# A change to a kernel

A Trainium2 kernel in raw Bass. Each change is traced through the code before it is run; then its result is given, and at the end why.

## The inputs

From the reference program:

~~~python
kernel_name = 'mk_gnn_ffn_d1_gnn_r32_0107b0'
~~~

The reference program's inputs, by name, type and shape:

~~~text
x: float32 [625, 256]
src: int32 [20000]
dst: int32 [20000]
L0_gnn_W0: float32 [512, 256]
L0_gnn_b0: float32 [256]
L0_gnn_W1: float32 [512, 256]
L0_gnn_b1: float32 [256]
L0_gnn_W2: float32 [512, 256]
L0_gnn_b2: float32 [256]
L0_gnn_Wf: float32 [1024, 256]
L0_gnn_bf: float32 [256]
L0_ffn_Wg: float32 [256, 8]
L0_ffn_bg: float32 [8]
L0_ffn_W1: float32 [8, 256, 512]
L0_ffn_b1: float32 [8, 512]
L0_ffn_W2: float32 [8, 512, 256]
L0_ffn_b2: float32 [8, 256]
~~~

## The kernel

This version passes the check below. Parts that the changes do not touch are left out, as marked.

~~~python
import concourse.bass as bass
from concourse import mybir
from contextlib import ExitStack
import numpy as np
NODES = 625
EDGES = 20000
D = 256
LEVELS = 3
EXPERTS = 8
HID = 512
EPS = 1e-5
# ... lines 12 to 17 stand in the diff
EP = 125
ET = EDGES // EP
EH = 2
EQ = ET // EH
# ... lines 22 to 39 left out
    return chunks_of(u)[0][0] if u < UNITS else CHUNKS
def turn_of_chunk(k):
    return 0 if k < UNROLL else 1 + (k - UNROLL) // (2 * UNROLL)
WD = 36
# ... lines 44 to 50 stand in the diff
WARM_GATE, WARM_ROUTE, WARM_GATHER = 6, 22, 14
ROUND = float(2 ** 30)
NOT_PICKED = 4096.0
MAX_TILES = (2 * NODES + EXPERTS * (P - 1)) // P
MAX_PAIRS = MAX_TILES // 2
SLOT_TILES = 2 * (MAX_PAIRS + 2)
SPARE = NODES
FIXED = -(-2 * NODES // P)
AHEAD = 5
assert FIXED % 4 == 2 and SPARE + P <= NPAD + P
def build(nc, x, src, dst, W, B, Wf, bf, Wg, bg, W1, b1, W2, b2, out):
# ... lines 62 to 68 left out
    with ctx:
        def sb(name, shape, dt, scope=ctx):
            return scope.enter_context(nc.sbuf_tensor(name, shape, dt))
        def sem(name):
            return ctx.enter_context(nc.semaphore(name))
        w1_sb = sb("w1_sb", [P, EXPERTS, KC, HID], f32)
        w2_sb = sb("w2_sb", [P, EXPERTS, HC, D], f32)
        wg_sb = sb("wg_sb", [P, KC, EXPERTS], f32)
        bg_bc = sb("bg_bc", [P, EXPERTS], f32)
        x_sb = sb("x_sb", [P, NT, D], f32)
        x1_sb = sb("x1_sb", [P, NT, D], f32)
        ident = sb("ident", [P, P], f32)
# ... lines 81 to 91 left out
        x2_rows = nc.dram_tensor("x2_rows", (NPAD + P, D), f32, kind="Internal").ap()
        count_lo = sb("count_lo", [P, P], i16)
        count_key = sb("count_key", [P, NT, max(TURN_W)], i16)
        gnn = ExitStack()
        z0 = sb("z0", [P, KC, NPAD], f32, gnn)
        ht_hi = sb("ht_hi", [P, KC, NPAD], f32r, gnn)
        ht_lo = sb("ht_lo", [P, KC, NPAD], f32r, gnn)
        hot_lo = sb("hot_lo", [EP, RING, P, CT], bf16, gnn)
        hot_key = sb("hot_key", [EP, RING * KSLOT], bf16, gnn)
        key_tables = sb("key_tables", [P, NT * sum(TURN_W) * CT], i16, gnn)
        diag = sb("diag", [P, NT, P], f32, gnn)
# ... lines 103 to 120 stand in the diff
        ys_lo = sb("ys_lo", [P, NT, D], f32r, gnn)
        xn = x1_sb
        src_nat = sb("src_nat", [EQ, EH, EP], i32, gnn)
        dst_nat = sb("dst_nat", [EQ, EH, EP], i32, gnn)
# ... lines 125 to 145 left out
        b2_bc = sb("b2_bc", [P, EXPERTS, D], f32, ffn)
        xc_t = sb("xc_t", [P, KC, NPAD], f32, ffn)
# ... lines 148 to 189 left out
        x2_f = sb("x2_f", [P, NT, D], f32, ffn)
        xg = sb("xg", [P, FIXED + 2, D], f32, ffn)
# ... lines 192 to 198 left out
        y_sb = sb("y_sb", [P, 4, D], f32, ffn)
        ffn.close()
        bank = [ctx.enter_context(nc.psum_tensor(f"bank{i}", [P, 512], f32)) for i in range(2)]
        cnt_ps = ctx.enter_context(nc.psum_tensor("cnt_ps", [P, 1024], f32))
        bank += [cnt_ps[:, 0:512], cnt_ps[:, 512:1024]]
        bank += [ctx.enter_context(nc.psum_tensor("bank4", [P, 512], f32))]
        g_ps = [ctx.enter_context(nc.psum_tensor(f"g_ps{i}", [P, 512], f32)) for i in range(3)]
        def g_tile(t):
            return g_ps[t // 2][:, (t % 2) * D:(t % 2) * D + D]
# ... lines 208 to 211 left out
        small_in = sem("small_in")
        w_in = [sem(f"w_in{l}") for l in range(LEVELS + 1)]
        ffn_w_in = sem("ffn_w_in")
        b1_in = sem("b1_in")
        b2_in = sem("b2_in")
        consts = sem("consts")
# ... lines 218 to 225 stand in the diff
        edge_nat_done = sem("edge_nat_done")
        span_ready = sem("span_ready")
        span_ps = sem("span_ps")
        span_read = sem("span_read")
# ... lines 230 to 257 left out
        xn_ready = sem("xn_ready")
# ... lines 259 to 271 left out
        cnt_read = sem("cnt_read")
        rdeg_ready = sem("rdeg_ready")
        b0_in = sem("b0_in")
        ut_hi_done = sem("ut_hi_done")
# ... lines 276 to 281 stand in the diff
        x1_ready = sem("x1_ready")
        sum_ps = sem("sum_ps")
        xc_t_ps = sem("xc_t_ps")
        xc_t_ready = sem("xc_t_ready")
# ... lines 286 to 311 left out
        all_scattered = sem("all_scattered")
        block = ctx.enter_context(nc.Block())
        x_rows = x[0:(NT - 1) * P, :].rearrange("(t p) d -> p t d", p=P)
        HALVES = [(0, 3 * P), (3 * P, NPAD)]
# ... lines 316 to 330 stand in the diff
        def gather_ps(h):
            return (bank[0], g_ps[1])[h][:, 0:D].rearrange("p (k s) -> p k s", k=KC)
        def pairs(eng):
            return eng.value_load(pairs_i[0:1, 0:1], min_val=1, max_val=MAX_PAIRS - FIXED // 2)
        def odd_tile(eng):
            return eng.value_load(pairs_i[0:1, 1:2], min_val=0, max_val=1)
        def experts_of(kind, a, b):
            _, ids = nc.values_load_multi_w_load_instructions(
# ... lines 339 to 341 left out
        def xc_bank(t):
            return (bank[0], bank[1], g_ps[0], g_ps[1], bank[0])[t][:, 0:D]
        def up_bank(s):
            return (bank[1], g_ps[0])[s % 2]
        def expert_of(eng, s):
            return eng.value_load(owner_i[0:1, ds(s, 1)], min_val=0, max_val=EXPERTS - 1)
        def pane(k):
            return (bank[0], bank[1], g_ps[1], g_ps[2])[k % PANES][:, 0:NT * TURN_W[turn_of_chunk(k)]]
# ... lines 350 to 362 left out
        def gen_pane(c):
            return bank[c % 2][:, 0:NT * WD].rearrange("p (n w) -> p n w", n=NT)
# ... lines 365 to 368 left out
        def gen_start(eng, c):
            return eng.value_load(gen_base_i[0:1, ds(c, 1)], min_val=0, max_val=NPAD)
        def edge_cols(a):
            return bank[3 + a][0:EP, 0:ET].rearrange("p (j q) -> p q j", j=EH)
        def span_cols(a):
            return (bank[2], g_ps[0])[a][:, 0:EQ]
        @block.sync
        def _(sp):
            def load_weights(l):
                if l < LEVELS:
                    sp.dma_start(w_stage[:, 0:2, :, :],
                                 W[l].rearrange("(h k p) d -> p h k d", h=2, k=KC)).then_inc(w_in[l], 16)
                sp.dma_start(w_stage[:, 2, :, :],
                             Wf[l * D:(l + 1) * D, :].rearrange("(k p) d -> p k d", k=KC)).then_inc(w_in[l], 16)
            sp.dma_start(dst_nat[:], dst.rearrange("(q j e) -> q j e", j=EH, e=EP)).then_inc(dst_in, 16)
            sp.dma_start(src_nat[:], src.rearrange("(q j e) -> q j e", j=EH, e=EP)).then_inc(src_in, 16)
            sp.wait_ge(x_zeroed, 1)
# ... lines 386 to 395 stand in the diff
            sp.dma_start(bg_bc[:], bg.partition_broadcast(P)).then_inc(ffn_w_in, 16)
            for e in range(EXPERTS):
                sp.dma_start(w1_sb[:, e, :, :], W1[e].rearrange("(k p) h -> p k h", k=KC)).then_inc(ffn_w_in, 16)
                sp.dma_start(w2_sb[:, e, :, :], W2[e].rearrange("(k p) d -> p k d", k=HC)).then_inc(ffn_w_in, 16)
            for l in range(1, LEVELS + 1):
                sp.wait_ge(w_split, l)
                load_weights(l)
                if l == 2:
                    sp.wait_ge(g_added, 1)
                    sp.wait_ge(ut_ready, 4)
                    sp.wait_ge(consts, 9)
                    for e in range(EXPERTS):
                        sp.dma_start(b1_bc[:, e, :], b1[e].partition_broadcast(P)).then_inc(b1_in, 16)
                    sp.dma_start(b2_bc[:], b2.rearrange("e d -> (e d)").partition_broadcast(P)
                                 .rearrange("p (e d) -> p e d", e=EXPERTS)).then_inc(b2_in, 16)
            sp.wait_ge(x1_ready, NT)
            sp.dma_start(out[0:(NT - 1) * P, :].rearrange("(t p) d -> p t d", p=P), x1_sb[:, 0:NT - 1, :])\
                .then_inc(x1_stored, 16)
            sp.dma_start(out[(NT - 1) * P:NODES, :], x1_sb[0:LAST, NT - 1, :]).then_inc(x1_stored, 16)
            sp.dma_start(out[SPARE:, :], x1_sb[:, 0, :]).then_inc(x1_stored, 16)
            sp.wait_ge(x2_f_done, NT)
            sp.dma_start(x2_rows[0:NPAD, :].rearrange("(t p) d -> p t d", p=P), x2_f[:]).then_inc(x2_stored, 16)
            sp.dma_start(x2_rows[NPAD:, :], x2_f[:, 0, :]).then_inc(x2_stored, 16)
            sp.wait_ge(experts_ready, 2)
            more = pairs(sp)
            is_odd = odd_tile(sp)
            for h in range(2):
                sp.wait_ge(x_got[h], more * 16 + 16)
            sp.wait_ge(scattered, more * 32 + is_odd * 16 + FIXED * 16)
            sp.sem_inc(all_scattered, 1)
        @block.gpsimd
        def _(pool):
            n = [0]
            def chain(ins):
                n[0] += 1
                ins.then_inc(pool_chain, 1)
                pool.wait_ge(pool_chain, n[0])
            pool.memset(x_sb[:, NT - 1, :], 0.0).then_inc(x_zeroed, 1)
            chain(pool.memset(ident[:], 0.0))
            pool.affine_select(out=ident[:], in_=ident[:], compare_op=ALU.not_equal, fill=1.0, base=0,
                               pattern=[[-1, P]], channel_multiplier=1).then_inc(consts, 1)
            pool.iota(count_lo[:], pattern=[[1, P]], base=0, channel_multiplier=0,
                      allow_small_or_imprecise_dtypes=True).then_inc(consts, 1)
# ... lines 439 to 445 stand in the diff
                last = pool.memset(limit[:, chunks_before(g * UNROLL):chunks_before((g + 1) * UNROLL)], float(w))
            last.then_inc(consts, 1)
            pool.memset(ones_bf[:], 1.0).then_inc(consts, 1)
            pool.iota(steps[:], pattern=[[WD, MAX_PASSES]], base=0, channel_multiplier=0,
                      allow_small_or_imprecise_dtypes=True).then_inc(consts, 1)
            pool.memset(a_f[:], 0.0).then_inc(a_zeroed, 1)
# ... lines 452 to 460 stand in the diff
            chain(pool.tensor_tensor(newton[:], newton[:], var_eps[:], ALU.mult))
            chain(pool.tensor_scalar(newton[:], newton[:], -0.5, 1.5, ALU.mult, ALU.add))
# ... lines 463 to 476 stand in the diff
                if l >= 2:
                    pool.wait_ge(z_done, 4 * (l - 1))
                    pool.wait_ge(g_added, l - 1)
                parts = [(2, w_stage[:, 2, :, :])]
                if l < LEVELS:
                    chain(pool.tensor_tensor(w_stage[:, 0, :, :], w_stage[:, 0, :, :], w_stage[:, 1, :, :], ALU.subtract))
                    parts = [(0, w_stage[:, 1, :, :]), (1, w_stage[:, 0, :, :]), (2, w_stage[:, 2, :, :])]
                for i, part in parts:
                    pool.tensor_copy(w_hi[:, r, :, i * D:(i + 1) * D], part).then_inc(pool_chain, 1)
                    n[0] += 1
                pool.wait_ge(pool_chain, n[0])
                for i, part in parts:
                    pool.tensor_tensor(w_lo[:, r, :, i * D:(i + 1) * D], part,
                                       w_hi[:, r, :, i * D:(i + 1) * D].bitcast(f32), ALU.subtract)\
# ... lines 491 to 496 left out
            pool.wait_ge(consts, 5)
            lo, hi = span_bc[0:1, 0, :], span_bc[0:1, 1, :]
            chain(pool.tensor_tensor(over[:], hi, limit[:], ALU.subtract))
            chain(pool.tensor_tensor(flags[:, 0:CHUNKS], over[:], lo, ALU.subtract))
# ... lines 501 to 506 stand in the diff
                      allow_small_or_imprecise_dtypes=True).then_inc(consts, 1)
            split_weights(1)
            for l in range(2, LEVELS + 1):
                split_weights(l)
# ... lines 511 to 517 left out
            pool.affine_select(out=iota_e[:], in_=iota_e[:], compare_op=ALU.is_ge, fill=-1.0, base=NODES - 1,
# ... lines 519 to 534 left out
            def scatter(b, rows):
                pool.indirect_dma_start(
                    out=out, out_offset=bass.IndirectOffsetOnAxis(ap=rows, axis=0),
                    in_=y_sb[:, b, :], in_offset=None, compute_op=ALU.add).then_inc(scattered, 16)
# ... lines 539 to 572 left out
        def _(act):
            act.wait_ge(consts, 1)
            act.activation(std[:], ident[:, 0:NT], ACT.Sqrt)
            act.activation(a_hi[:, 2:, :], ident[:, 0:1].unsqueeze(2).broadcast_to((P, NT - 2, AW)), ACT.Copy,
                           scale=0.0).then_inc(a_zeroed, 1)
            def key_table(g):
                w = TURN_W[g]
                act.copy(turn_keys(g), count_key[:, :, 0:w].unsqueeze(3).broadcast_to((P, NT, w, CT)))\
                    .then_inc(tables, 1)
            act.wait_ge(consts, 2)
            act.copy(iota_lo[:], count_lo[:].unsqueeze(2).broadcast_to((P, P, CT))).then_inc(tables, 1)
            act.wait_ge(edge_lo_done, 1)
            act.copy(edge_nat[:, 0, :, :], lo_nat[:]).then_inc(edge_nat_done, 1)
            act.wait_ge(consts, 3)
            key_table(0)
            act.wait_ge(edge_t_done, 1)
            act.copy(edge_rel[:, 0, :].rearrange("p (q j) -> p q j", j=EH), edge_cols(0)).then_inc(edge_col_done, 1)
# ... lines 590 to 592 left out
            def chunk_starts(a):
                _, starts = nc.values_load_multi_w_load_instructions(
                    base_i[0:1, a:a + 8], engines=(mybir.EngineType.Activation,), min_val=0, max_val=NODES - 1,
                    skip_runtime_bounds_check_because="the least of a chunk's node numbers, which are below NODES")
                return starts
            def write_pair(g, a, starts):
                for k in (a, a + 1):
# ... lines 600 to 602 left out
                    act.copy((a_hi, a_f)[k % 2][:, :, ds(starts[k - a], TURN_W[g])],
# ... lines 604 to 612 left out
            act.copy(edge_key[:].rearrange("p (q j) -> p q j", j=EH), edge_cols(1)).then_inc(edge_key_done, 1)
            act.wait_ge(var_ready, 1)
            act.activation(std[:], var_eps[:], ACT.Sqrt).then_inc(std_ready, 1)
            def xn_row(t):
                act.activation(xn[:, t, :], x_sb[:, t, :], ACT.Identity, bias=shift[:, t:t + 1], scale=rstd[:, t:t + 1])\
                    .then_inc(xn_ready, 1)
            def w_upper(i):
                act.copy(w_hi[:, 0, :, i * D:(i + 1) * D], w_stage[:, (1, 0, 2)[i], :, :]).then_inc(w_hi_done, 1)
            def ht_upper(i):
                (h, c) = Z_OUT[i]
                act.wait_ge(xn_t_done, i + 1)
                a, b = HALVES[h]
                act.copy(ht_hi[:, c, a:b], xn_bank(i)).then_inc(ht_hi_done, 1)
            def own0_out(i):
                cols, c = part(i)
                act.wait_ge(own0_ps, i + 1)
# ... lines 629 to 640 stand in the diff
            starts = chunk_starts(16)
            for j in range(4):
                write_pair(1, 16 + 2 * j, starts[2 * j:2 * j + 2])
                xn_row(1 + j)
# ... lines 645 to 682 left out
            def gen_write_turn(turn, g):
                for c in range(UNROLL):
# ... lines 685 to 687 left out
                    act.copy(a_f[:, :, ds(start, WD)], gen_pane(c)).then_inc(gen_written, 1)
            act.wait_ge(meta_ready, 1)
            with act.If(general(act) > 0):
                act.sem_inc(gen_written, 2)
                act.wait_ge(gen_ready, 1)
                with act.Fori(0, pass_count(act)) as v:
                    act.wait_ge(gen_base, v + 1)
                    act.sem_inc(pass_begun, 1)
# ... lines 696 to 703 stand in the diff
                    if l == 0:
                        act.wait_ge(z0_ready, i + 1)
                    else:
# ... lines 707 to 714 stand in the diff
            for i in range(NT):
                act.wait_ge(xc_t_ps, i + 1)
                act.copy(xc_t[:, :, i * P:(i + 1) * P], xc_bank(i).rearrange("p (k s) -> p k s", k=KC))\
                    .then_inc(xc_t_ready, 1)
# ... lines 719 to 721 left out
            for t in range(NT):
                act.activation(x2_f[:, t, :], x1_sb[:, t, :], ACT.Identity, bias=shift[:, t:t + 1], scale=rstd[:, t:t + 1])\
                    .then_inc(x2_f_done, 1)
            act.activation(warm[:], std[:], ACT.Gelu)
            def x_transposed(s, h):
                act.wait_ge(x_t_done, s - 1)
                act.copy(xt[:, :, h * P:(h + 1) * P], bank[0][:, 0:D].rearrange("p (k s) -> p k s", k=KC))\
# ... lines 729 to 732 left out
            def h_transposed(s):
                act.wait_ge(t_done, s + 1)
                act.copy(h_t[:], bank[2].rearrange("p (k s) -> p k s", k=HC)).then_inc(h_t_ready, 1)
            def x_gathered(h):
                act.wait_ge(gathered, h + 1)
                act.copy(xt[:, :, h * P:(h + 1) * P], gather_ps(h)).then_inc(xt_ready, 1)
# ... lines 739 to 759 left out
        def _(dve):
# ... lines 761 to 766 left out
            def chain(ins):
                mark(ins)
                wait_marked()
            dve.memset(a_hi[:, 0:2, :].bitcast(f32), 0.0).then_inc(a_zeroed, 1)
            dve.wait_ge(dst_in, 16)
            chain(dve.tensor_reduce(span[:, 0:1], dst_nat[:], AX.XY, ALU.min))
            dve.wait_ge(consts, 1)
            dve.tensor_scalar(span_diag[:, 0, :], ident[0:EQ, 0:EQ], span[:, 0:1], None, ALU.mult)\
# ... lines 775 to 784 left out
            def relative_keys(t0, c0, c1):
# ... lines 786 to 790 left out
                dve.tensor_tensor(rel, key, lo, ALU.subtract).then_inc(edge_col_done, 1)
# ... lines 792 to 797 left out
            dve.wait_ge(consts, 5)
            dve.tensor_tensor(base_i[:], span_bc[0:1, 0, :], base_floor[:], ALU.max).then_inc(base_ready, 1)
            def hot_pair(b):
# ... lines 801 to 804 left out
                dve.tensor_tensor(hot_lo[:, u % RING:u % RING + 2, :, :],
                                  iota_lo[0:EP].unsqueeze(1).broadcast_to((EP, 2, P, CT)),
                                  rel[:, 0].unsqueeze(2).broadcast_to((EP, 2, P, CT)), ALU.is_equal)
                dve.tensor_tensor(hot_keys(u, 2),
                                  turn_keys(u // UNROLL)[0:EP].rearrange("p n w i -> p (n w) i").unsqueeze(1)
                                  .broadcast_to((EP, 2, NT * w, CT)),
                                  rel[:, 1].unsqueeze(2).broadcast_to((EP, 2, NT * w, CT)), ALU.is_equal)\
# ... lines 812 to 817 left out
            chain(dve.tensor_reduce(span[:, 1:2], dst_nat[:], AX.XY, ALU.max))
            dve.tensor_scalar(span_diag[:, 1, :], ident[0:EQ, 0:EQ], span[:, 1:2], None, ALU.mult)\
# ... lines 820 to 823 left out
            for t in range(NT):
                last = dve.bn_stats(stats[:, t, :], x_sb[:, t, :])
            chain(last)
            for t in range(NT):
                last = dve.bn_aggr(mv[:, t, :], stats[:, t, :])
            chain(last)
            dve.tensor_scalar(var_eps[:], mv[:, :, 1], EPS, None, ALU.add).then_inc(var_ready, 1)
# ... lines 831 to 840 left out
            dve.tensor_tensor(w_stage[:, 0, :, :], w_stage[:, 0, :, :], w_stage[:, 1, :, :], ALU.subtract)\
# ... lines 842 to 847 left out
            for i in range(3):
                dve.wait_ge(w_hi_done, i + 1)
                last = dve.tensor_tensor(w_lo[:, 0, :, i * D:(i + 1) * D], w_stage[:, (1, 0, 2)[i], :, :],
                                         w_hi[:, 0, :, i * D:(i + 1) * D].bitcast(f32), ALU.subtract)
# ... lines 852 to 855 left out
            for i in range(4):
                (a, b), c = HALVES[Z_OUT[i][0]], Z_OUT[i][1]
                dve.wait_ge(ht_hi_done, i + 1)
                dve.tensor_tensor(ht_lo[:, c, a:b], xn_bank(i), ht_hi[:, c, a:b].bitcast(f32),
                                  ALU.subtract).then_inc(ht_ready, 1)
            dve.wait_ge(flagged, 1)
            chain(dve.tensor_reduce(meta[:], flags[:], AX.X, ALU.max))
            dve.tensor_scalar(meta_i[:], meta[:], 0.0, None, ALU.is_ge).then_inc(meta_ready, 1)
            def ys_lower(l, t):
                dve.wait_ge(ys_hi_done, l * NT + t + 1)
                if l == 0:
# ... lines 867 to 875 stand in the diff
                    dve.tensor_tensor(a_hi[:, u, COLS[h]], a_hi[:, u, COLS[h]].bitcast(f32), a_f[:, u, COLS[h]],
                                      ALU.add).then_inc(a_added, 1)
            hot_pair(13)
            hot_pair(14)
            hot_pair(15)
            ys_lower(0, 0)
            dve.wait_ge(tables, 6)
            hot_pair(16)
            ys_lower(0, 1)
            hot_pair(17)
            ys_lower(0, 2)
            add_halves(0, SPLIT_CHUNK)
            hot_pair(18)
            ys_lower(0, 3)
            hot_pair(19)
            ys_lower(0, 4)
            add_halves(1, CHUNKS)
            def gen_windows():
                dve.tensor_tensor(edge_rel[:, 1, :].rearrange("p (c i) -> p c i", i=CT),
                                  edge_key[:].rearrange("p (c i) -> p c i", i=CT),
                                  gen_span[0:EP, 0, :].unsqueeze(2).broadcast_to((EP, UNITS, CT)), ALU.subtract)
                dve.tensor_copy(gen_base_i, gen_span[0:1, 0, :]).then_inc(gen_base, 1)
            def gen_hot_turn(turn, g):
# ... lines 899 to 901 left out
                for c in range(0, UNROLL, GRING):
                    dve.wait_ge(gen_free, turn * UNROLL + (c + GRING))
                    pair = edge_turn[:, :, c * CT:(c + GRING) * CT].rearrange("p a (c i) -> p a c i", i=CT)
                    dve.tensor_tensor(hot_lo[:, 0:GRING, :, :],
                                      iota_lo[0:EP].unsqueeze(1).broadcast_to((EP, GRING, P, CT)),
                                      pair[:, 0].unsqueeze(2).broadcast_to((EP, GRING, P, CT)), ALU.is_equal)
                    dve.tensor_tensor(gen_keys(),
                                      iota_key[0:EP].unsqueeze(1).broadcast_to((EP, GRING, NT * WD, CT)),
                                      pair[:, 1].unsqueeze(2).broadcast_to((EP, GRING, NT * WD, CT)), ALU.is_equal)\
                        .then_inc(gen_hot, GRING)
                dve.wait_ge(gen_hot, turn * UNROLL + UNROLL)
            with dve.If(general(dve) > 0):
# ... lines 914 to 917 left out
                dve.wait_ge(consts, 9)
                dve.wait_ge(gen_step, 4)
                dve.tensor_tensor(gen_width, gen_span[0:1, 1, :], gen_span[0:1, 0, :], ALU.subtract).then_inc(gen_step, 1)
# ... lines 921 to 925 left out
                dve.tensor_reduce(passes, needed, AX.X, ALU.add).then_inc(gen_step, 1)
                dve.wait_ge(gen_step, 8)
                dve.memset(a_f[:], 0.0).then_inc(gen_zeroed, 1)
# ... lines 929 to 932 left out
                with dve.Fori(0, pass_count(dve)) as v:
# ... lines 934 to 937 left out
                    dve.sem_inc(pass_begun, 1)
                    with dve.Fori(0, TURNS) as g:
                        gen_hot_turn(v * TURNS + g, g)
                    dve.tensor_scalar(gen_span[:, 0, :], gen_span[:, 0, :], float(WD), float(NPAD),
# ... lines 942 to 948 stand in the diff
                dve.wait_ge(own0_ready, i + 1)
                dve.tensor_tensor(z0[:, c, cols], z0[:, c, cols], cnt_f[:, cols], ALU.mult).then_inc(own0_scaled, 1)
            def add_gathered(i):
                cols, c = part(i)
                dve.wait_ge(own0_scaled, i + 1)
                dve.wait_ge(z_done, i + 1)
                dve.tensor_tensor(z0[:, c, cols], z0[:, c, cols], z_bank(i), ALU.add).then_inc(z0_ready, 1)
            def ut_lower(l, i):
                cols, c = part(i)
                dve.wait_ge(ut_hi_done, 4 * l + i + 1)
                dve.scalar_tensor_tensor(ut_lo[:, c, cols], z0[:, c, cols] if l == 0 else z_bank(i), 0.0,
                                         ut_hi[:, c, cols].bitcast(f32), ALU.max, ALU.subtract).then_inc(ut_ready, 1)
# ... lines 961 to 963 left out
            mark(dve.tensor_tensor(diag[:], cnt_f[:].rearrange("p (t m) -> p t m", t=NT),
                                   ident[:].unsqueeze(1).broadcast_to((P, NT, P)), ALU.mult))
# ... lines 966 to 970 left out
            mark(dve.tensor_reduce(deg_col[:], diag[:], AX.X, ALU.add))
            add_gathered(3)
            ut_lower(0, 2)
            ut_lower(0, 3)
            wait_marked()
# ... lines 976 to 987 stand in the diff
            for t in range(NT):
                same_bank = [u for u in range(NT) if u // 2 == t // 2]
                dve.wait_ge(g_done, same_bank[-1] + 1)
                dve.scalar_tensor_tensor(x1_sb[:, t, :], g_tile(t), rdeg_col[:, t:t + 1], x1_sb[:, t, :],
                                         ALU.mult, ALU.add).then_inc(x1_ready, 1)
# ... lines 993 to 996 left out
            chain(last)
            for t in range(NT):
                last = dve.bn_aggr(mv[:, t, :], stats[:, t, :])
            chain(last)
            dve.tensor_scalar(var_eps[:], mv[:, :, 1], EPS, None, ALU.add).then_inc(var_ready, 1)
            tokens = (P, NT, EXPERTS)
            dve.wait_ge(sum_ps, 1)
            mark(dve.tensor_tensor(mean_sum[:], mv[:, :, 0].unsqueeze(2).broadcast_to(tokens),
                                   bank[2][:, 0:EXPERTS].unsqueeze(1).broadcast_to(tokens), ALU.mult))
            dve.wait_ge(std_ready, 2)
            chain(dve.reciprocal(rstd_half[:], std[:]))
            chain(dve.tensor_tensor(newton[:], var_eps[:], rstd_half[:], ALU.mult))
            chain(dve.tensor_tensor(std_sum[:], std[:], newton[:], ALU.add))
            mark(dve.reciprocal(rstd_half[:], std_sum[:]))
            mark(dve.scalar_tensor_tensor(bias_std[:], std_sum[:].unsqueeze(2).broadcast_to(tokens), 0.5,
                                          bg_bc[:].unsqueeze(1).broadcast_to(tokens), ALU.mult, ALU.mult))
            dve.wait_ge(score_ps, 1)
            wait_marked()
            mark(dve.tensor_tensor(score[:], bank[4][:, 0:NT * EXPERTS].rearrange("p (t e) -> p t e", t=NT), mean_sum[:],
                                   ALU.subtract))
            dve.tensor_scalar(rstd[:], rstd_half[:], 2.0, None, ALU.mult).then_inc(shift_ready, 1)
            dve.scalar_tensor_tensor(shift[:], mv[:, :, 0], -2.0, rstd_half[:], ALU.mult, ALU.mult).then_inc(shift_ready, 1)
            wait_marked()
            chain(dve.tensor_tensor(score[:], score[:], bias_std[:], ALU.add))
            for t in range(NT):
                last = dve.max(best[:, t, :], score[:, t, :])
            chain(last)
            for t in range(NT):
                last = dve.max_index(best_id[:, t, :], best[:, t, :], score[:, t, :])
            chain(last)
            dve.wait_ge(ffn_consts, 11)
            two = (P, 2, NT, EXPERTS)
            chain(dve.tensor_tensor(pick[:], iota_e[:].unsqueeze(1).broadcast_to(two),
                                    best_id[:, :, 0:2].rearrange("p t k -> p k t").unsqueeze(3).broadcast_to(two),
                                    ALU.is_equal))
            dve.tensor_tensor(both_bf[:], pick[:, 0, :, :], pick[:, 1, :, :], ALU.add).then_inc(both_ready, 1)
            dve.wait_ge(both_ready, 1)
            mark(dve.tensor_scalar(not_picked[:], both_bf[:], -NOT_PICKED, NOT_PICKED + 1.0, ALU.mult, ALU.add))
            wait_marked()
            dve.wait_ge(prefix_ps, 1)
            total = bank[4][:, 128:128 + EXPERTS]
            before = bank[4][:, 256:256 + NT * EXPERTS].rearrange("p (t e) -> p t e", t=NT)
            mark(dve.tensor_scalar(slots_up[:], total, (P - 1) / 2.0, ROUND, ALU.add, ALU.add))
            mark(dve.tensor_tensor(slot[:], before, not_picked[:], ALU.add))
            wait_marked()
            chain(dve.tensor_tensor_scan(slot_end[:, 1:], slots_up[:], round_off[:], 0.0, ALU.add, ALU.add))
            chain(dve.tensor_tensor(slot[:], slot[:], slot_end[:, 0:EXPERTS].unsqueeze(1).broadcast_to(tokens), ALU.add))
            chain(dve.tensor_reduce(place_0[:], slot[:], AX.X, ALU.min))
            def one_hot(h, place, a, b):
                dve.tensor_tensor(hot_slot[:, h, a:b, :], iota_p[:].unsqueeze(1).broadcast_to((P, b - a, P)),
                                  place[:, a:b].unsqueeze(2).broadcast_to((P, b - a, P)), ALU.is_equal)\
# ... lines 1048 to 1074 left out
            def add_b1(s, h, e):
                dve.wait_ge(up_done, s + 1)
                dve.tensor_tensor(h_pre[:, h, :], up_bank(h)[:, :], b1_bc[:, ds(e, 1), :], ALU.add).then_inc(pre_ready, 1)
            def add_b2(s, b, e):
                dve.wait_ge(down_done, s + 1)
                dve.tensor_tensor(y_sb[:, b, :], bank[3][:, 0:D], b2_bc[:, ds(e, 1), :], ALU.add).then_inc(y_ready, 1)
# ... lines 1081 to 1097 left out
            dve.tensor_tensor(row_in_tile[:].rearrange("p c k s t -> p c (k s) t"),
                              in_tile[:].rearrange("p k s t -> p (k s) t").unsqueeze(1).broadcast_to(parts_of),
                              row_part[:].unsqueeze(2).broadcast_to(parts_of), ALU.mult).then_inc(row_pairs_ready, 1)
# ... lines 1101 to 1108 left out
            dve.tensor_tensor(row_of[:], row_1[:], unused[:], ALU.add).then_inc(rows_ready, 1)
# ... lines 1110 to 1133 left out
        def _(pe):
# ... lines 1135 to 1142 left out
            pe.wait_ge(consts, 4)
# ... lines 1144 to 1151 left out
            def ys_product(l, t):
                r, cols, o = l % 2, slice(t * P, (t + 1) * P), ys_bank(l, t)
# ... lines 1154 to 1157 left out
                last.then_inc(ys_done, 1)
            def own0_product(i):
                cols, c = part(i)
# ... lines 1161 to 1165 left out
            def g_product(l, t, hi, lo, first=False):
                r, cols = l % 2, slice(t * P, (t + 1) * P)
                for k in range(KC):
                    last = exact3(g_tile(t), (hi[:, k, cols], lo[:, k, cols]),
                                  (w_hi[:, r, k, 2 * D:], w_lo[:, r, k, 2 * D:]), first and t % 2 == 0 and k == 0,
                                  l in (0, LEVELS) and k == KC - 1)
                return last
# ... lines 1173 to 1199 left out
            for i, (h, c) in enumerate(Z_OUT):
                a, b = HALVES[h]
                for t in range(a // P, b // P):
                    pe.wait_ge(xn_ready, t + 1)
                    last = pe.transpose(xn_bank(i)[:, t * P - a:(t + 1) * P - a], xn[:, t, c * P:(c + 1) * P], ident[:])
# ... lines 1205 to 1219 left out
            pe.wait_ge(ys_ready, 1)
            own0_product(1)
            pe.wait_ge(ys_ready, 2)
# ... lines 1223 to 1227 left out
            pe.wait_ge(ys_ready, 3)
# ... lines 1229 to 1232 left out
            def gen_sum_turn(turn, g):
                for c in range(UNROLL):
# ... lines 1235 to 1238 left out
                    for i in range(CT):
                        last = pe.matmul(bank[c % 2][:, 0:NT * WD], hot_lo[:, c % GRING, :, i],
                                         gen_keys()[:, c % GRING, :, i], start=i == 0, stop=False, skip_group_check=True)
                    last.then_inc(gen_free, 1)
                    pe.wait_ge(gen_written, turn * UNROLL + (c + 2))
                    pe.matmul(gen_pane(c), ident[:], a_f[:, :, ds(start, WD)], start=False, stop=True,
                              skip_group_check=True).then_inc(gen_done, 1)
            pe.wait_ge(meta_ready, 1)
            is_general = general(pe)
            with pe.If(is_general > 0):
                pe.sem_inc(gen_free, GRING)
                pe.wait_ge(gen_ready, 1)
                with pe.Fori(0, pass_count(pe)) as v:
                    pe.wait_ge(gen_base, v + 1)
                    pe.sem_inc(pass_begun, 1)
                    with pe.Fori(0, TURNS) as g:
# ... lines 1255 to 1261 stand in the diff
                    for cols in parts:
                        last = pe.matmul(cnt_ps[:, cols], ones, a_t[:, u, cols], start=u == 0, stop=u == NT - 1,
                                         skip_group_check=True)
                last.then_inc(cnt_done, 1)
            with pe.If(is_general > 0):
                degrees(ones_sq[:].bitcast(f32), a_f)
            with pe.Else():
                degrees(ones_sq[:], a_hi)
            pe.wait_ge(a_written, CHUNKS)
            def gathered_sum(i, y_parts, a_t, first):
                cols, c = part(i)
                m = slice(c * P, (c + 1) * P)
                for u in range(NT):
                    for y in y_parts:
                        step = pe.matmul(z_bank(i), y[:, u, m], a_t[:, u, cols],
# ... lines 1277 to 1295 stand in the diff
                            pe.wait_ge(cnt_read, 1)
# ... lines 1297 to 1334 stand in the diff
                if t in (0, 3):
                    pe.wait_ge(ut_ready, 4 * LEVELS - (0 if t else 2))
                g_product(LEVELS, t, ut_hi, ut_lo).then_inc(g_done, 1)
            pe.wait_ge(ffn_w_in, 16 * (2 + 2 * EXPERTS))
            for k in range(KC):
                last = pe.matmul(bank[2][:, 0:EXPERTS], ones_sq[:].bitcast(f32), wg_sb[:, k, :], start=k == 0,
                                 stop=k == KC - 1, skip_group_check=True)
            last.then_inc(sum_ps, 1)
            def x1_transposes(t):
                pe.wait_ge(x1_ready, t + 1)
                for k in range(KC):
                    last = pe.transpose(xc_bank(t)[:, k * P:(k + 1) * P], x1_sb[:, t, k * P:(k + 1) * P], ident[:])
                last.then_inc(xc_t_ps, 1)
            def gate(t):
                pe.wait_ge(xc_t_ready, t + 1)
                o = bank[4][:, t * EXPERTS:(t + 1) * EXPERTS]
                for k in range(KC):
                    last = pe.matmul(o, xc_t[:, k, t * P:(t + 1) * P], wg_sb[:, k, :], start=k == 0, stop=k == KC - 1,
                                     skip_group_check=True)
# ... lines 1354 to 1367 left out
            total, before = bank[4][:, 128:128 + EXPERTS], bank[4][:, 256:256 + NT * EXPERTS]
            pe.matmul(before, tri_bf[:], both_bf[:].rearrange("p t e -> p (t e)"), start=True, stop=False,
                      skip_group_check=True)
            for j in range(1, NT):
                pe.matmul(before[:, j * EXPERTS:], ones_bf[:], both_bf[:, 0:NT - j, :].rearrange("p t e -> p (t e)"),
                          start=False, stop=j == NT - 1, skip_group_check=True)
            for t in range(NT):
                last = pe.matmul(total, ones_bf[:], both_bf[:, t, :], start=False, stop=t == NT - 1,
                                 skip_group_check=True)
            last.then_inc(prefix_ps, 1)
            def gather(h):
                for t in range(NT):
                    if t in (0, 3):
                        pe.wait_ge(hot_ready, 3 if h else 1 + t // 3)
                    for k in range(KC):
                        last = pe.matmul(gather_ps(h)[:, k, :], x2_f[:, t, k * P:(k + 1) * P], hot_slot[:, h, t, :],
                                         start=t == 0 and k == 0, stop=t == NT - 1, skip_group_check=True)
# ... lines 1385 to 1466 left out
~~~

## The check

Each version is built for the chip and then run in the instruction-level simulator with its race detector on. The run must end, and the outputs must be finite and agree with the reference within bounds. A version can fail by a data race, a semaphore race, a deadlock, NaN or inf, wrong values, a read of memory that it has not written, or a refusal by the build. The simulator fills memory that was never written with NaN and refuses most reads of bytes that still belong to an earlier tile.

## Change 1, to the kernel above

~~~diff
--- before.py
+++ after.py
@@ -12,6 +12,7 @@
 P = 128
 NT = -(-NODES // P)
 NPAD = NT * P
+USED = NODES + NODES % 2
 LAST = NODES - (NT - 1) * P
 KC = D // P
 HC = HID // P
@@ -44,7 +45,6 @@
 GRING = 2
 AW = NPAD + WD
 MAX_PASSES = -(-NODES // WD)
-LOW = 32
 KEY = 1024
 assert 2 * CT * EP < 4096
 assert GRING * NT * WD * CT <= RING * KSLOT
@@ -103,18 +103,14 @@
         w_stage = sb("w_stage", [P, 3, KC, D], f32, gnn)
         w_hi = sb("w_hi", [P, 2, KC, 3 * D], f32r, gnn)
         w_lo = sb("w_lo", [P, 2, KC, 3 * D], f32r, gnn)
-        b_rows = sb("b_rows", [P, D], f32, gnn)
-        b_split = sb("b_split", [P, D], f32r, gnn)
-        row_pick = sb("row_pick", [P, P], f32r, gnn)
-        row_mask = sb("row_mask", [P, LEVELS + 1], f32, gnn)
+        b_level = sb("b_level", [P, LEVELS - 1, D], f32, gnn)
         b0_col = sb("b0_col", [P, KC], f32, gnn)
         a_f = sb("a_f", [P, NT, AW], f32, gnn)
         a_hi = sb("a_hi", [P, NT, AW], f32r, gnn)
         cnt_f = sb("cnt_f", [P, NPAD], f32, gnn)
-        cnt_r = sb("cnt_r", [P, NPAD], f32r, gnn)
         deg_col = sb("deg_col", [P, NT], f32, gnn)
         rdeg_col = sb("rdeg_col", [P, NT], f32, gnn)
-        b_level = sb("b_level", [P, LEVELS - 1, D], f32r, gnn)
+        ys_f = sb("ys_f", [P, NT, D], f32, gnn)
         ut_hi = sb("ut_hi", [P, KC, NPAD], f32r, gnn)
         ut_lo = sb("ut_lo", [P, KC, NPAD], f32r, gnn)
         ys_hi = sb("ys_hi", [P, NT, D], f32r, gnn)
@@ -218,8 +214,8 @@
         x_zeroed = sem("x_zeroed")
         pool_chain = sem("pool_chain")
         w_split = sem("w_split")
-        b_zeroed = sem("b_zeroed")
-        b_ready = sem("b_ready")
+        bf_added = sem("bf_added")
+        u_zeroed = sem("u_zeroed")
         ffn_consts = sem("ffn_consts")
         vec = sem("vec")
         edge_lo_done = sem("edge_lo_done")
@@ -276,6 +272,7 @@
         ut_ready = sem("ut_ready")
         ys_done = sem("ys_done")
         ys_hi_done = sem("ys_hi_done")
+        ys_f_ready = sem("ys_f_ready")
         ys_ready = sem("ys_ready")
         z_done = sem("z_done")
         g_done = sem("g_done")
@@ -316,15 +313,16 @@
         Z_OUT = [(h, c) for h in range(2) for c in range(KC)]
         def part(i):
             (h, c) = Z_OUT[i]
-            return slice(*HALVES[h]), c
+            return slice(HALVES[h][0], min(HALVES[h][1], USED)), c
         def xn_bank(i):
             (a, b) = HALVES[Z_OUT[i][0]]
             return (bank[2], bank[3], bank[4], g_ps[0])[i][:, 0:b - a]
         def z_bank(i):
-            return bank[i][:, 0:HALVES[Z_OUT[i][0]][1] - HALVES[Z_OUT[i][0]][0]]
+            cols, _ = part(i)
+            return bank[i][:, 0:cols.stop - cols.start]
         def own0_bank(i):
-            (a, b) = HALVES[Z_OUT[i][0]]
-            return (g_ps[0], bank[4])[i % 2][:, 0:b - a]
+            cols, _ = part(i)
+            return (g_ps[0], bank[4])[i % 2][:, 0:cols.stop - cols.start]
         def ys_bank(l, t):
             return bank[(4, 2, 3, 2, 3)[t] if l == 0 else (4, 2, 3)[t % 3]][:, 0:D]
         COLS = [slice(0, SPLIT), slice(SPLIT, NPAD)]
@@ -386,10 +384,8 @@
             sp.dma_start(x_sb[:, 0:NT - 1, :], x_rows).then_inc(x_in, 16)
             sp.dma_start(x_sb[0:LAST, NT - 1, :], x[(NT - 1) * P:NODES, :]).then_inc(x_in, 16)
             load_weights(0)
-            sp.wait_ge(b_zeroed, 1)
-            for i, b in enumerate(B + [bf]):
-                for row in (i, LOW + i):
-                    sp.dma_start(b_rows[row:row + 1, :], b.unsqueeze(0)).then_inc(small_in, 16)
+            for l in range(1, LEVELS):
+                sp.dma_start(b_level[:, l - 1, :], B[l].partition_broadcast(P)).then_inc(small_in, 16)
             sp.dma_start(b0_col[:], B[0].rearrange("(k p) -> p k", k=KC), allow_slow_non_contiguous=True)\
                 .then_inc(b0_in, 16)
             sp.dma_start(wg_sb[:], Wg.rearrange("(k p) e -> p k e", k=KC)).then_inc(ffn_w_in, 16)
@@ -439,7 +435,6 @@
             pool.iota(count_key[:], pattern=[[KEY, NT], [1, max(TURN_W)]], base=0, channel_multiplier=0,
                       allow_small_or_imprecise_dtypes=True).then_inc(consts, 1)
             pool.memset(ones_sq[:].bitcast(f32), 1.0).then_inc(consts, 1)
-            pool.memset(b_rows[:], 0.0).then_inc(b_zeroed, 1)
             pool.memset(base_floor[:, 0:SPLIT_CHUNK], 0.0)
             pool.memset(base_floor[:, SPLIT_CHUNK:], float(SPLIT))
             for g, w in enumerate(TURN_W):
@@ -452,9 +447,8 @@
             chain(pool.memset(tri_bf[:], 0.0))
             pool.affine_select(out=tri_bf[:], in_=tri_bf[:], compare_op=ALU.is_ge, fill=1.0, base=0,
                                pattern=[[-1, P]], channel_multiplier=1).then_inc(consts, 1)
-            pool.wait_ge(consts, 1)
-            chain(pool.tensor_tensor(row_mask[:], ident[:, 0:LEVELS + 1], ident[:, LOW:LOW + LEVELS + 1], ALU.add))
-            pool.tensor_copy(row_pick[:], row_mask[:, LEVELS:].broadcast_to((P, P))).then_inc(b_ready, 1)
+            pool.memset(ut_hi[:, :, USED:].bitcast(f32), 0.0).then_inc(u_zeroed, 1)
+            pool.memset(ut_lo[:, :, USED:].bitcast(f32), 0.0).then_inc(u_zeroed, 1)
             pool.wait_ge(var_ready, 1)
             pool.wait_ge(rstd_rough, 1)
             chain(pool.tensor_tensor(newton[:], rstd[:], rstd[:], ALU.mult))
@@ -463,14 +457,6 @@
             chain(pool.tensor_tensor(rstd[:], rstd[:], newton[:], ALU.mult))
             chain(pool.tensor_tensor(shift[:], mv[:, :, 0], rstd[:], ALU.mult))
             pool.tensor_scalar(shift[:], shift[:], -1.0, None, ALU.mult).then_inc(rstd_ready, 1)
-            pool.wait_ge(small_in, 16 * 2 * (LEVELS + 1))
-            chain(pool.tensor_copy(b_split[:], b_rows[:]))
-            pool.tensor_tensor(b_split[LOW:2 * LOW, :], b_rows[LOW:2 * LOW, :], b_split[LOW:2 * LOW, :].bitcast(f32),
-                               ALU.subtract).then_inc(b_ready, 1)
-            pool.wait_ge(b_ready, 2)
-            for l in range(1, LEVELS):
-                pool.tensor_tensor(b_level[:, l - 1, :], b_split[:].bitcast(f32),
-                                   row_mask[:, l:l + 1].broadcast_to((P, D)), ALU.mult).then_inc(b_ready, 1)
             def split_weights(l):
                 r = l % 2
                 pool.wait_ge(w_in[l], 32 if l < LEVELS else 16)
@@ -501,6 +487,9 @@
             chain(pool.tensor_tensor(flags[:, CHUNKS:2 * CHUNKS - 2], hi[:, 0:CHUNKS - 2], lo[:, 2:], ALU.subtract))
             pool.tensor_scalar(flags[:, 2 * CHUNKS - 2:], lo[:, SPLIT_CHUNK:SPLIT_CHUNK + 2], -1.0,
                                float(SPLIT - 1), ALU.mult, ALU.add).then_inc(flagged, 1)
+            pool.wait_ge(xn_ready, NT)
+            pool.dma_start(x_sb[:], bf.unsqueeze(0).unsqueeze(0).broadcast_to((P, NT, D)), accum_op=ALU.add)\
+                .then_inc(bf_added, 16)
             pool.wait_ge(a_added, 2 * NT)
             pool.iota(iota_key.rearrange("p (n w) i -> p n w i", n=NT),
                       pattern=[[KEY, NT], [1, WD], [0, CT]], base=0, channel_multiplier=0,
@@ -629,12 +618,12 @@
                 act.activation(z0[:, c, cols], own0_bank(i), ACT.Identity, bias=b0_col[:, c:c + 1])\
                     .then_inc(own0_ready, 1)
             def ys_upper(l, t):
-                act.wait_ge(ys_done, l * NT + t + 1)
-                if l == 0:
-                    act.copy(ys_hi[:, t, :], ys_bank(l, t)).then_inc(ys_hi_done, 1)
-                else:
-                    act.activation(ys_hi[:, t, :], ys_bank(l, t), ACT.Copy, scale=rdeg_col[:, t:t + 1])\
-                        .then_inc(ys_hi_done, 1)
+                if l:
+                    act.wait_ge(ys_f_ready, (l - 1) * NT + t + 1)
+                    act.copy(ys_hi[:, t, :], ys_f[:, t, :]).then_inc(ys_hi_done, 1)
+                    return
+                act.wait_ge(ys_done, t + 1)
+                act.copy(ys_hi[:, t, :], ys_bank(l, t)).then_inc(ys_hi_done, 1)
             write_chunks(1, 8, 16)
             act.wait_ge(rstd_ready, 1)
             xn_row(0)
@@ -696,8 +685,6 @@
                     with act.Fori(0, TURNS) as g:
                         gen_write_turn(v * TURNS + g, g)
                 act.drain().then_inc(gen_complete, 1)
-            act.wait_ge(cnt_read, 1)
-            act.copy(cnt_r[:], cnt_f[:]).then_inc(cnt_read, 1)
             for l in range(LEVELS):
                 for i in range(4):
                     cols, c = part(i)
@@ -707,8 +694,6 @@
                         act.wait_ge(z_done, 4 * l + i + 1)
                     act.activation(ut_hi[:, c, cols], z0[:, c, cols] if l == 0 else z_bank(i), ACT.Relu)\
                         .then_inc(ut_hi_done, 1)
-                if l == 0:
-                    act.wait_ge(rdeg_ready, 1)
                 if l < LEVELS - 1:
                     for t in range(NT):
                         ys_upper(l + 1, t)
@@ -867,9 +852,12 @@
                     dve.tensor_tensor(ys_lo[:, t, :], ys_bank(l, t), ys_hi[:, t, :].bitcast(f32),
                                       ALU.subtract).then_inc(ys_ready, 1)
                 else:
-                    dve.scalar_tensor_tensor(ys_lo[:, t, :], ys_bank(l, t), rdeg_col[:, t:t + 1],
-                                             ys_hi[:, t, :].bitcast(f32), ALU.mult, ALU.subtract)\
+                    dve.tensor_tensor(ys_lo[:, t, :], ys_f[:, t, :], ys_hi[:, t, :].bitcast(f32), ALU.subtract)\
                         .then_inc(ys_ready, 1)
+            def ys_full(l, t):
+                dve.wait_ge(ys_done, l * NT + t + 1)
+                dve.scalar_tensor_tensor(ys_f[:, t, :], ys_bank(l, t), rdeg_col[:, t:t + 1], b_level[:, l - 1, :],
+                                         ALU.mult, ALU.add).then_inc(ys_f_ready, 1)
             def add_halves(h, ready):
                 dve.wait_ge(a_written, ready)
                 for u in range(NT):
@@ -942,7 +930,7 @@
                                       ALU.add, ALU.min).then_inc(gen_moved, 1)
                     dve.wait_ge(gen_moved, v + 1)
             dve.wait_ge(cnt_done, 1)
-            dve.tensor_copy(cnt_f[:], cnt_ps[:, 0:NPAD]).then_inc(cnt_read, 1)
+            dve.tensor_copy(cnt_f[:, 0:USED], cnt_ps[:, 0:USED]).then_inc(cnt_read, 1)
             dve.wait_ge(cnt_read, 1)
             def scale_own0(i):
                 cols, c = part(i)
@@ -976,12 +964,19 @@
             chain(dve.tensor_scalar(deg_col[:], deg_col[:], 1.0, None, ALU.max))
             dve.reciprocal(rdeg_col[:], deg_col[:]).then_inc(rdeg_ready, 1)
             dve.wait_ge(rdeg_ready, 1)
+            dve.wait_ge(bf_added, 16)
+            dve.wait_ge(small_in, 16 * (LEVELS - 1))
             dve.wait_ge(g_added, 1)
             for t in range(NT):
                 dve.tensor_tensor(x1_sb[:, t, :], g_tile(t), x_sb[:, t, :], ALU.add).then_inc(x_added, 1)
             for l in range(1, LEVELS):
                 for t in range(NT):
-                    ys_lower(l, t)
+                    ys_full(l, t)
+                    if t:
+                        dve.wait_ge(ys_f_ready, (l - 1) * NT + t)
+                        ys_lower(l, t - 1)
+                dve.wait_ge(ys_f_ready, l * NT)
+                ys_lower(l, NT - 1)
                 for i in range(4):
                     ut_lower(l, i)
             dve.wait_ge(x_added, NT)
@@ -1255,7 +1250,7 @@
                         gen_sum_turn(v * TURNS + g, g)
                 pe.wait_ge(gen_complete, 1)
             pe.wait_ge(ys_ready, NT)
-            parts = [slice(0, 512), slice(512, NPAD)]
+            parts = [slice(0, 512), slice(512, USED)]
             def degrees(ones, a_t):
                 for u in range(NT):
                     pe.wait_ge(a_added, NT + u + 1)
@@ -1277,19 +1272,17 @@
                                          start=first and u == 0 and y is y_parts[0],
                                          stop=u == NT - 1 and y is y_parts[-1], skip_group_check=True)
                 step.then_inc(z_done, 1)
-            def own_part(l, i, bias, cnt):
+            def own_part(l, i):
                 cols, c = part(i)
-                m = slice(c * P, (c + 1) * P)
-                pe.matmul(z_bank(i), bias[:, l - 1, m], cnt[:, cols], start=True, stop=False, skip_group_check=True)
                 for k in range(KC):
                     exact3(z_bank(i), (w_hi[:, l % 2, k, D + c * P:D + (c + 1) * P],
                                        w_lo[:, l % 2, k, D + c * P:D + (c + 1) * P]),
-                           (ut_hi[:, k, cols], ut_lo[:, k, cols]), False, False)
+                           (ut_hi[:, k, cols], ut_lo[:, k, cols]), k == 0, False)
             def add_h(l):
                 for t in range(NT):
                     step = g_product(l, t, ut_hi, ut_lo, l == 1)
                 step.then_inc(g_added, 1)
-            def level_sums(l, y_parts, a_t, bias, cnt):
+            def level_sums(l, y_parts, a_t):
                 if l == 0:
                     for i in range(4):
                         if i == 2:
@@ -1297,38 +1290,35 @@
                         gathered_sum(i, y_parts, a_t, True)
                 else:
                     pe.wait_ge(ut_ready, 4 * (l - 1) + 2)
-                    own_part(l, 0, bias, cnt)
-                    own_part(l, 1, bias, cnt)
+                    own_part(l, 0)
+                    own_part(l, 1)
                     for t in range(NT):
                         if t == 1:
                             pe.wait_ge(ut_ready, 4 * l)
                         if t >= 3:
-                            pe.wait_ge(ys_ready, l * NT + t - 2)
+                            pe.wait_ge(ys_f_ready, (l - 1) * NT + t - 2)
                         ys_product(l, t)
-                    pe.wait_ge(ys_ready, l * NT + 3)
-                    own_part(l, 3, bias, cnt)
+                    pe.wait_ge(ys_f_ready, (l - 1) * NT + 3)
+                    own_part(l, 3)
                     pe.wait_ge(x_added, NT)
                     add_h(l)
+                    pe.wait_ge(ys_f_ready, l * NT)
+                    own_part(l, 2)
                     pe.wait_ge(ys_ready, (l + 1) * NT)
-                    own_part(l, 2, bias, cnt)
                     for i in range(4):
                         gathered_sum(i, y_parts, a_t, False)
             for l in range(LEVELS):
                 if l:
                     pe.wait_ge(w_split, l + 1)
-                if l == 1:
-                    pe.wait_ge(cnt_read, 2)
                 with pe.If(is_general > 0):
-                    level_sums(l, [ys_hi[:].bitcast(f32), ys_lo[:].bitcast(f32)], a_f, b_level[:].bitcast(f32), cnt_f)
+                    level_sums(l, [ys_hi[:].bitcast(f32), ys_lo[:].bitcast(f32)], a_f)
                 with pe.Else():
-                    level_sums(l, [ys_hi, ys_lo], a_hi, b_level, cnt_r)
+                    level_sums(l, [ys_hi, ys_lo], a_hi)
                 if l == 0:
-                    pe.wait_ge(b_ready, 2 + (LEVELS - 1))
+                    pe.wait_ge(u_zeroed, 2)
                     pe.wait_ge(own0_ready, 4)
                     for t in range(NT):
-                        pe.matmul(g_tile(t), row_pick[:], b_split[:], start=t % 2 == 0, stop=False, skip_group_check=True)
-                    for t in range(NT):
-                        last = g_product(0, t, ht_hi, ht_lo)
+                        last = g_product(0, t, ht_hi, ht_lo, True)
                     last.then_inc(g_added, 1)
             pe.wait_ge(w_split, LEVELS + 1)
             for t in range(NT):
~~~

### Trace

1. Inventory, in diff order.
 - `USED = NODES + NODES % 2`: 625 + 1 = 626. `NPAD` stays 640. `LOW` goes.
 - SBUF: `b_rows`, `b_split`, `row_pick`, `row_mask`, `cnt_r` go. `b_level` becomes f32. `ys_f` [P, 5, 256] f32 is new.
 - Semaphores: `b_zeroed` and `b_ready` go; `bf_added`, `u_zeroed`, `ys_f_ready` come.
 - `part`, `z_bank`, `own0_bank`: second half becomes 384:626, width 242.
 - sync: `B[l]` is broadcast into `b_level`, two `small_in` increments.
 - gpsimd: zeroes `ut_hi`/`ut_lo` columns 626:640; drops the bias split; adds an accumulating DMA of `bf` into `x_sb`.
 - scalar: `ys_upper` copies from `ys_f` for l ≥ 1; the `cnt_r` copy and the `rdeg_ready` wait go.
 - vector: `ys_full` is new; `cnt_f` is copied over 0:626 only; waits on `bf_added` and `small_in`.
 - tensor: `degrees` stops at 626; `own_part` starts with k == 0; the bias matmuls go; waits move to `ys_f_ready`.

2. Algebra of the bias move. Before, `own_part` added bias times count. Now `ys_f` = bank · rdeg + B[l], gathered through the counts. For column v the sum over u of A[u,v]·B equals cnt[v]·B, since `degrees` sums the same A over u. `bf` moves from a matmul into `x_sb`, which `x1_sb = g + x` picks up. The arithmetic agrees.

3. Do removed waits leave anything short? `b_ready` and `b_zeroed` are gone on both sides in the printed hunks. `small_in` receives 16·2 = 32, and the vector engine waits 16·(LEVELS − 1) = 32. `cnt_read` loses its second increment together with its only printed wait for 2; the remaining waits ask for 1. Balanced.

4. Is the `bf` DMA ordered with readers of `x_sb`? `pool.wait_ge(xn_ready, NT)` follows all five normalising activations, which follow `rstd_ready`, which follows `var_ready` and so the `bn_stats` reads. The next read, in the `x_added` loop, follows `dve.wait_ge(bf_added, 16)`. The Trainium skill's DMA page places accumulation on the GpSimd queue and says a full 16 means landed. The source repeats but the destination names each element once. Closed by the `bf_added` wait.

5. Do the `ut` pad columns hold data? `ys_product` at t = 4 uses `slice(512, 640)`; level sums write only to 626. `pool.memset(ut_hi[:, :, USED:].bitcast(f32), 0.0)` and its twin fill 626:640, and tensor waits `u_zeroed` 2 before level 1. That gap is covered.

6. Slot cycle for l = 1. Tensor issues t = 0, 1, 2 into banks 4, 2, 3. At t = 3 it waits `ys_f_ready` 1, which needs `ys_done` 6, produced by t = 0. At t = 4 it waits 2. `own_part(1, 3)` waits 3, covering the bank 3 read of t = 2. `own_part(1, 2)` waits 5, covering the bank 2 read of t = 4. Scalar's `ys_upper(1, t)` waits t + 1; vector's `ys_lower(1, t-1)` waits `ys_hi_done` 5 + t. Vector runs `ys_full(1, t-1)` before `ys_lower(1, t-1)`, so nothing circles. The last is `ys_lower(1, 4)` after `ys_f_ready` 5.
 For l = 2, `ys_full(2,0)` overwrites `ys_f[:, 0]` only after vector has passed `ys_hi_done` 10, so scalar's reads are complete. `ys_hi` is rewritten after level 2's `ys_done`, and matmuls complete in program order, so level 1's gathers have read it.

7. `own_part` now opens with `k == 0` for its first product. Banks 0 and 1 follow `ut_ready` 4(l−1)+2; banks 2 and 3 follow the waits in step 6. Each group thereby clears its bank's written-bits before accumulating. The body of `exact3` is not printed, but its flag argument is used the same way in `g_product`.

8. The narrowed `cnt_f`. The lines: `parts = [slice(0, 512), slice(512, USED)]` fills `cnt_ps` up to 625, and `dve.tensor_copy(cnt_f[:, 0:USED], cnt_ps[:, 0:USED])` writes columns 0..625. Who reads columns 626..639?
 `scale_own0` and `add_gathered` use `cols` from `part`, ending at 626. That is safe.
 The unchanged line `dve.tensor_tensor(diag[:], cnt_f[:].rearrange("p (t m) -> p t m", t=NT), ident...)` reads all of `cnt_f[:]`, 640 columns. For t = 0 it covers 0..127, for t = 2 256..383, for t = 4 512..639. In t = 4, m = 114..127 is columns 626..639.
 Does another line write them under that name? The tensor is `sb("cnt_f", [P, NPAD], f32, gnn)`. The copy was its only printed writer, formerly whole, and the diff adds no memset like the one given to `ut_hi`. No printed line fills the 14 columns.

9. Following the value. The simulator's fill for unwritten bytes is NaN, so `diag[:, 4, 114:128]` is NaN on all 128 partitions; multiplication by the identity's zeros does not remove it. `dve.tensor_reduce(deg_col[:], diag[:], AX.X, ALU.add)` sums m, so `deg_col[:, 4]` is NaN on every partition, including rows 0..112 that are real nodes 512..624. `tensor_scalar(..., 1.0, None, ALU.max)` may propagate NaN or return 1; the Trainium skill does not say. By propagation, `rdeg_col[:, 4]` is NaN and `ys_full(1, 4)` carries it into every gathered sum. With the other reading, those nodes' degrees become 1 and values are wrong. NaN already exists in `diag` and `deg_col` either way.

10. Can a branch avoid this? The copy and the `diag` product stand outside `dve.If(general...)`, so every run executes them. Lines 966 to 970 are unseen, but they come after the `diag` instruction was traced, so its own read is already fixed.

11. Weighing. Ordering, semaphore counts and bank reuse held. The certain fault is the full-width `diag` read of a `cnt_f` now written to 626 columns. It is a read of unwritten bytes, whose form under this simulator is a NaN in `diag` and then in `deg_col`. The forecast is failure by NaN on the way, with a reported unwritten read as the nearest alternative name.

Verdict before the run: it produces NaN or inf (chance of passing: 6 in 100).

### Result

The version read memory that it had not written, or went out of bounds.

~~~text
RuntimeError: Attempt to read data for sbuf tensor cnt_f (id: 40) accessed memory that's partially uninitialized
~~~

## Trying a fix

Step 8 found this fault: the `cnt_f` that the message calls partially uninitialized lacks columns 626 to 639 when `diag` reads all 640. A repair must supply zero counts there, ordered before `diag`; a Pool memset counted on `u_zeroed` does so and keeps the narrow copy.

~~~diff
--- before.py
+++ after.py
@@ -450,4 +450,5 @@
             pool.memset(ut_hi[:, :, USED:].bitcast(f32), 0.0).then_inc(u_zeroed, 1)
             pool.memset(ut_lo[:, :, USED:].bitcast(f32), 0.0).then_inc(u_zeroed, 1)
+            pool.memset(cnt_f[:, USED:], 0.0).then_inc(u_zeroed, 1)
             pool.wait_ge(var_ready, 1)
             pool.wait_ge(rstd_rough, 1)
@@ -931,4 +932,5 @@
                     dve.wait_ge(gen_moved, v + 1)
             dve.wait_ge(cnt_done, 1)
+            dve.wait_ge(u_zeroed, 3)
             dve.tensor_copy(cnt_f[:, 0:USED], cnt_ps[:, 0:USED]).then_inc(cnt_read, 1)
             dve.wait_ge(cnt_read, 1)
@@ -1316,5 +1318,5 @@
                     level_sums(l, [ys_hi, ys_lo], a_hi)
                 if l == 0:
-                    pe.wait_ge(u_zeroed, 2)
+                    pe.wait_ge(u_zeroed, 3)
                     pe.wait_ge(own0_ready, 4)
                     for t in range(NT):
~~~

The memset and the copy fill all 640 columns, and the wait for 3 orders the memset before `diag`. A padding node then has count 0 and degree 1. Both waiters ask for the full count, and Pool reaches the memset before its wait on `var_ready`, so no cycle arises. The main risk is a second fault after `diag`, in the `ys_f` path or in shifted memory shared with left-out lines. Chance of passing: 77 in 100.

The patched version passed the check.

The run confirms that the zeroed columns close the fault, for the check alone, as the patched version was not run on a chip. The patch cures it and keeps the narrow copy and the narrow `degrees`. The copy and the tensor engine's wait now also follow Pool's third memset. The try's "must supply zero counts" is too strict: in the printed lines, any finite values written there reach `deg_col` only in padding rows. A `chain`ed memset on the vector engine before the copy is another place, untested.

## Why change 1 failed

The rule is the check's: a vector instruction may read only bytes of an SBUF tensor that some instruction has written. Before the change, the full-width copy and `slice(512, NPAD)` met it with computed counts.

Harm on a chip is unclear. Off the diagonal a stale value meets an identity zero, so finite leftovers reach only `deg_col` partitions 114 to 127 of tile 4, which are padding. A leftover NaN or infinity would spoil its own partition of that tile.

The trace in hindsight. Step 8 decided it, and the patched version bears it out. The cause was reached, but the predicted form was not.

Step 11's "whose form under this simulator is a NaN in `diag`" is false: the read was refused before any NaN was reported. Step 9's "NaN already exists in `diag` and `deg_col` either way" falls with it, as do that step's earlier claims that `diag` and `deg_col` hold NaN. The result leaves the `ALU.max` question in step 9 unanswered.

Step 7 leaned on the unprinted body of `exact3`, and step 5 on part of the body of `ys_product`. The patched version supports them in the simulator, along with steps 3, 4 and 6.

To carry over. When a change narrows the writes of a buffer from its padded width to its used width, list every reader that reaches the dropped columns, such as the one of `cnt_f[:]` rearranged into tiles. Then trim that reader and those of its result, fill the padding once and order the fill before the read, or keep the padding written along the entire producer chain, here `degrees` and the copy.
